# A change to a kernel

A Trainium2 kernel in Tile. Each change is traced through the code before it is run; then its result is given, and at the end why.

## The inputs

From the reference program:

~~~python
kernel_name = 'mk_gnn_resnorm_d4_gnn_r16_9bc49c'
~~~

The reference program's inputs, by name, type and shape:

~~~text
x: float32 [3125, 128]
src: int32 [50000]
dst: int32 [50000]
edge_attr_128: float32 [50000, 128]
edge_weight: float32 [50000]
L0_gnn_W1: float32 [128, 128]
L0_gnn_b1: float32 [128]
L0_gnn_W2: float32 [128, 128]
L0_gnn_b2: float32 [128]
L0_gnn_W3: float32 [128, 128]
L0_gnn_b3: float32 [128]
L1_gnn_weight_l: float32 [128, 128]
L1_gnn_weight_r: float32 [128, 128]
L1_gnn_att: float32 [1, 4, 32]
L1_gnn_bias: float32 [128]
L2_gnn_W_f: float32 [384, 128]
L2_gnn_b_f: float32 [128]
L2_gnn_W_s: float32 [384, 128]
L2_gnn_b_s: float32 [128]
L3_gnn_conv_W: float32 [10, 128, 128]
L3_gnn_conv_b: float32 [10, 128]
L3_gnn_ln_g: float32 [10, 128]
L3_gnn_ln_b: float32 [10, 128]
L3_gnn_res_W: float32 [128, 128]
L3_gnn_res_b: float32 [128]
L3_gnn_res_g: float32 [128]
L3_gnn_res_beta: float32 [128]
~~~

## The kernel

This version passes the check below. Parts that the changes do not touch are left out, as marked.

~~~python
import math
from contextlib import ExitStack
import concourse.bass as bass
import concourse.tile as tile
from concourse import mybir
from concourse._compat import with_exitstack
from concourse.masks import make_identity
F32 = mybir.dt.float32
I32 = mybir.dt.int32
BF16 = mybir.dt.bfloat16
AF = mybir.ActivationFunctionType
OP = mybir.AluOpType
AX = mybir.AxisListType
PSUM = bass.MemoryType.PSUM
DRAM = bass.MemoryType.DRAM
P = 128
D = 128
KC = 4
G = KC * P
ROWS = 7
BW = 464
CK = 5
LATE = 6
SC = 14
PASSES = ((20, 28, 4, 7, 5), (16, 20, 4, 5, 4), (12, 17, 0, 4, 3), (3, 12, 0, 3, 1), (0, 3, 0, 1, 0))
BELOW = ((20, 5), (16, 4), (12, 3), (3, 1))
FROM = ((17, 4),)
HALF = 4
BLOCKS = ((0, 4), (4, 4), (8, 3), (11, 3))
SE = SC * P
NEAR = 40
SPAN = SC + 2 * NEAR
HEADS, HD = 4, 32
HB = HD + 1
SW = HEADS * (HB + 1)
# ... lines 36 to 41 left out
def tile_gnn_stack(ctx: ExitStack, tc: tile.TileContext, a: dict, out: bass.AP):
    nc = tc.nc
    N = out.shape[0]
    NP = a["x"].shape[0]
    NT = NP // P
    NCH = a["dst_c"].shape[1]
    NG = NCH // KC
    NB = math.ceil(NT / 4)
    NBK = math.ceil(N / BW)
    L3 = a["L3_gnn_conv_W"].shape[0]
    assert max(NP * NP, NCH * P + HALF * NP * BW) < 1 << 24
    assert HALF < NBK <= 2 * HALF and NP <= NBK * BW
    const = ctx.enter_context(tc.tile_pool(name="const", bufs=1))
    keep = ctx.enter_context(tc.tile_pool(name="keep", bufs=1))
    dram = ctx.enter_context(tc.tile_pool(name="dram", bufs=1, space=DRAM))
    SPARE = NCH * P
    tables_adj = [(dram.tile([SPARE + (b1 - b0) * NP * BW, 1], F32, name=f"adj{b0}"), b0, b1)
                  for b0, b1 in ((0, HALF), (HALF, NBK))]
    def bank(b):
        table, b0, _ = tables_adj[b >= HALF]
        at = SPARE + (b - b0) * NP * BW
# ... lines 63 to 72 stand in the diff
    def row_bcast(pool, vec, n, name):
# ... lines 74 to 96 stand in the diff
        ve.tensor_single_scalar(outer, dst, lo * BW - 0.5, op=OP.is_lt)
        ve.tensor_single_scalar(step, dst, hi * BW - 0.5, op=OP.is_gt)
        ve.tensor_max(outer, outer, step)
# ... lines 100 to 115 stand in the diff
            for name in names:
                v = a[name]
                held[name] = pool.tile([P, ROWS * G], v.dtype, name=name)
                nc.sync.dma_start(held[name][:, :n], bass.AP(
                    tensor=v.tensor, offset=v.offset + g * G, ap=[[0, P], [1, n]]))
        at = (g % ROWS) * G
        return [held[name][:, at:at + G] for name in names]
    def follow(ins, before):
        tc.add_manual_dep(ins.ins, before.ins.name, ORDER, reason="their order")
    class InOrder:
        def __init__(self, engine):
            self.engine, self.last = engine, None
        def __getattr__(self, name):
            def issue(*args, **kwargs):
                ins = getattr(self.engine, name)(*args, **kwargs)
                if self.last:
                    follow(ins, self.last)
                self.last = ins
                return ins
            return issue
    writers = {}
    def after_writers(ins, table):
        for w in writers.get(table.name, ()):
            tc.add_manual_dep(ins.ins, w.ins.name, SYNC, reason="rows that it may have written")
        return ins
    def scatter(table, index, cols, values, add):
        group = []
        for j, c in enumerate(cols):
            s = after_writers(nc.gpsimd.indirect_dma_start(
                out=table[:], out_offset=bass.IndirectOffsetOnAxis(ap=index[:, c:c + 1], axis=0),
                in_=values(j), in_offset=None, **({"compute_op": OP.add} if add else {})), table)
            for w in group:
                tc.declare_no_dep(s.ins, w.ins, reason="other rows of the table")
            group.append(s)
        writers[table.name] = group
    def gather(to, table, index, c):
        after_writers(nc.gpsimd.indirect_dma_start(
            out=to, out_offset=None, in_=table[:NP, :],
            in_offset=bass.IndirectOffsetOnAxis(ap=index[:, c:c + 1], axis=0)), table)
    def table_rows(to, table):
        after_writers(nc.sync.dma_start(to, table[:NP, :].rearrange("(t p) d -> p t d", p=P)), table)
    def first_rows(pool, spare0, row_f, n, name):
        sp_i = pool.tile([P, n // KC, KC], I32, name=name + "_i")
        nc.gpsimd.iota(sp_i, pattern=[[0, n // KC], [P, KC]], base=spare0, channel_multiplier=1)
        d = pool.tile([P, n], F32, name=name)
        nc.vector.tensor_sub(d, sp_i.rearrange("p a b -> p (a b)"), row_f)
        return d
    NS = NCH // SC
    assert NCH % SC == 0
    first_i = keep.tile([1, NS + 1], I32, name="first_i")
    first_f = keep.tile([P, NS + 1], F32, name="first_f")
    iota_p = const.tile([P, 1], F32, name="iota_p")
    nc.gpsimd.iota(iota_p, pattern=[[0, 1]], base=0, channel_multiplier=1,
                   allow_small_or_imprecise_dtypes=True)
# ... lines 170 to 177 stand in the diff
            nc.sync.dma_start(first_i[:, 1:NS], bass.AP(
                tensor=dst.tensor, offset=dst.offset + SE, ap=[[0, 1], [SE, NS - 1]]))
            ones = one.tile([P, P], F32, name="ones")
            nc.vector.memset(ones, 1.0)
            spread = one.tile([P, NS + 1], F32, name="spread")
            nc.vector.memset(spread, 0.0)
            nc.vector.tensor_copy(spread[0:1], first_i)
            firsts = ps.tile([P, NS + 1], F32, name="firsts")
            nc.tensor.matmul(firsts, ones, spread, start=True, stop=True)
            nc.vector.tensor_copy(first_f, firsts)
            run = one.tile([P, NCH + NEAR], I32, name="run")
            nc.vector.memset(run, NP)
            nc.sync.dma_start(run[:P - 1, :], bass.AP(
                tensor=dst.tensor, offset=dst.offset, ap=[[NCH, P - 1], [1, NCH + NEAR]]))
            nc.sync.dma_start(run[P - 1:, :NCH], bass.AP(
                tensor=dst.tensor, offset=dst.offset + (P - 1) * NCH, ap=[[NCH, 1], [1, NCH]]))
            bad = one.tile([P, 3 + len(BELOW + FROM)], F32, name="bad")
            for i, (c, b) in enumerate(BELOW + FROM):
                nc.vector.tensor_single_scalar(bad[:, 3 + i:4 + i], first_f[:, c:c + 1], b * BW - 0.5,
                                               op=OP.is_gt if i < len(BELOW) else OP.is_lt)
            scr = one.tile([P, NCH], F32, name="scr")
            nc.vector.scalar_tensor_tensor(scr, run[:, :NCH], 0.0, run[:, 1:NCH + 1], op0=OP.add,
                                           op1=OP.is_gt, accum_out=bad[:, 0:1])
            nc.vector.tensor_tensor(scr, run[:, :NCH], run[:, NEAR:], op=OP.is_equal)
            nc.vector.scalar_tensor_tensor(scr, run[:, :NCH], float(N), scr, op0=OP.is_lt, op1=OP.mult,
                                           accum_out=bad[:, 2:3])
            nc.vector.scalar_tensor_tensor(scr[:, :NS], first_f[:, 1:], 1.0 - P, first_f[:, :NS],
                                           op0=OP.add, op1=OP.is_gt, accum_out=bad[:, 1:2])
            total = ps.tile([P, 3 + len(BELOW + FROM)], F32, name="total")
# ... lines 207 to 215 stand in the diff
            tc.tile_pool(name="build2", bufs=2) as b2,
            tc.tile_pool(name="build3", bufs=4) as b3,
            tc.tile_pool(name="build_ps", bufs=1, space=PSUM) as bps,
        ):
            blank = b1.tile([P, NCH], F32, name="blank")
# ... lines 221 to 233 stand in the diff
            nc.vector.tensor_single_scalar(lo_i, dst_i, P - 1, op=OP.bitwise_and)
            hi_i = b1.tile([P, NCH], I32, name="hi_i")
            nc.vector.tensor_single_scalar(hi_i, dst_i, P.bit_length() - 1, op=OP.logical_shift_right)
            lo = b1.tile([P, NCH], F32, name="lo")
            nc.vector.tensor_copy(lo, lo_i)
            hi = b1.tile([P, NCH], F32, name="hi")
            nc.vector.tensor_copy(hi, hi_i)
            before_d = b1.tile([P, NCH], F32, name="before_d")
            deg_ps = bps.tile([P, NT], F32, name="deg_ps")
            held = {}
            for g in range(NG):
                c0 = g * KC
                drow, srow, wrow = edge_rows(b2, g, held, ("dst_r", "src_r", "ew_r"))
                krow = b2.tile([P, G], F32, name="krow")
                nc.vector.scalar_tensor_tensor(krow, srow, float(NP), drow, op0=OP.mult, op1=OP.add)
                total = b3.tile([P, KC], F32, name="total")
                before = b3.tile([P, KC], F32, name="before")
                for j in range(KC):
                    kc = key[:, c0 + j:c0 + j + 1]
                    n = (j + 1) * P
                    scr = b2.tile([P, G], F32, name="scr")
                    nc.vector.scalar_tensor_tensor(scr[:, :G - j * P], krow[:, j * P:], kc, wrow[:, j * P:],
                                                   op0=OP.is_equal, op1=OP.mult,
# ... lines 257 to 265 left out
                for table, place, outer, away in places:
                    sp = b3.tile([P, KC], F32, name="sp")
                    nc.vector.tensor_max(sp, before, outer[:, c0:c0 + KC])
                    nc.vector.scalar_tensor_tensor(sp, sp, 0.5, away[:, c0:c0 + KC],
                                                   op0=OP.is_gt, op1=OP.mult)
                    at = b3.tile([P, KC], I32, name="at")
                    nc.vector.tensor_add(at, sp, place[:, c0:c0 + KC])
                    scatter(table, at, range(KC), lambda j: total[:, j:j + 1], True)
                ohl = b2.tile([P, KC, P], F32, name="ohl")
                nc.vector.tensor_tensor(ohl, iota_f[:, None, :].to_broadcast([P, KC, P]),
                                        lo[:, c0:c0 + KC, None].to_broadcast([P, KC, P]), op=OP.is_equal)
                nc.vector.tensor_mul(ohl, ohl, ew_c[:, c0:c0 + KC, None].to_broadcast([P, KC, P]))
                ohh = b2.tile([P, KC, NT], F32, name="ohh")
                nc.vector.tensor_tensor(ohh, iota_f[:, None, :NT].to_broadcast([P, KC, NT]),
                                        hi[:, c0:c0 + KC, None].to_broadcast([P, KC, NT]), op=OP.is_equal)
                for j in range(KC):
                    nc.tensor.matmul(deg_ps, ohl[:, j, :], ohh[:, j, :], start=(g == 0 and j == 0),
                                     stop=(g == NG - 1 and j == KC - 1))
            spare = first_rows(b1, NP, dst_f, NCH, "spare")
            nc.vector.scalar_tensor_tensor(spare, before_d, 0.5, spare, op0=OP.is_gt, op1=OP.mult)
            nc.vector.tensor_add(dst_w, spare, dst_f)
            deg = b1.tile([P, NT], F32, name="deg")
            nc.vector.tensor_scalar_add(deg, deg_ps, 1.0)
            root = b1.tile([P, NT], F32, name="root")
            nc.vector.tensor_scalar_max(root, deg, 1e-30)
            nc.scalar.activation(root, root, AF.Sqrt)
# ... lines 292 to 310 stand in the diff
                    nc.vector.memset(t, none)
                nc.sync.dma_start(t[p0:p1], bass.AP(tensor=v.tensor, offset=v.offset + e0 + p0 * C - left,
                                                    ap=[[C, p1 - p0], [1, left + C + W]]))
                if p0:
                    nc.sync.dma_start(t[:1, left:], bass.AP(tensor=v.tensor, offset=v.offset + e0,
                                                            ap=[[C, 1], [1, C + W]]))
                for p in range(p1, P):
                    n = left + NCH * P - e0 - p * C
# ... lines 319 to 331 stand in the diff
            def prepare(q):
                t = st[q]
                C, mid = t["C"], slice(W, W + t["C"])
                key = scratch.tile([P, W + C + W], F32, name=f"key{q}")
                ve.scalar_tensor_tensor(key, t["src"], float(NP), t["dst"], op0=OP.mult, op1=OP.add)
                both = ps.tile([P, 512], F32, name="both")
                ve.tensor_copy(both[:, :W + C], key[:, :W + C])
                ve.tensor_copy(both[:, 256:256 + C + W], t["ew"])
                same = scratch.tile([P, W, W + CM], BF16, name="same")[:, :, :W + C]
                ve.tensor_tensor(same, shifts(key, 1, W + C),
                                 both[:, None, :W + C].to_broadcast([P, W, W + C]), op=OP.is_equal)
                more = scratch.tile([P, W, CM], F32, name="more")[:, :, :C]
                ve.tensor_tensor(more, same[:, :, W:], shifts(both, 257, C), op=OP.mult)
                t["sum"] = ps.tile([P, 2, 256], F32, name="sum")
                for k in range(W):
                    pe_.matmul(t["sum"][:, 0, :C], ident, more[:, k, :], start=(k == 0), stop=(k == W - 1))
                for k in range(W):
                    pe_.matmul(t["sum"][:, 1, :C], ident_b, same[:, k, W - 1 - k:W - 1 - k + C],
                               start=(k == 0), stop=(k == W - 1))
                t["own"] = own = scratch.tile([P, C], F32, name=f"own{q}")
                ve.tensor_tensor(own, t["src"][:, mid], t["dst"][:, mid], op=OP.is_equal)
                ve.tensor_add(own, own, t["ew"][:, :C])
                dst = scratch.tile([P, C], F32, name=f"dst_f{q}")
                ve.tensor_copy(dst, t["dst"][:, mid])
                t["at"] = scratch.tile([P, C], F32, name=f"at_f{q}")
# ... lines 357 to 363 stand in the diff
                nc.gpsimd.iota(spare, pattern=[[1, C]], base=t["e0"], channel_multiplier=C)
                t["away"] = away = scratch.tile([P, C], F32, name=f"away{q}")
                ve.tensor_tensor(away, spare, t["at"], op=OP.subtract)
                part = scratch.tile([P, C], I32, name=f"lo{q}")
                ve.tensor_single_scalar(part, t["dst"][:, mid], P - 1, op=OP.bitwise_and)
                t["lo"] = scratch.tile([P, C], F32, name=f"lo_f{q}")
                ve.tensor_copy(t["lo"], part)
                part = scratch.tile([P, C], I32, name=f"hi{q}")
                ve.tensor_single_scalar(part, t["dst"][:, mid], P.bit_length() - 1, op=OP.logical_shift_right)
                t["hi"] = scratch.tile([P, C], F32, name=f"hi_f{q}")
                ve.tensor_copy(t["hi"], part)
            def settle(q):
                t = st[q]
                C = t["C"]
                total = pool.tile([P, C], F32, name=f"total{q}")
                ve.tensor_add(total, t["own"], t["sum"][:, 0, :C])
                ve.tensor_max(t["outer"], t["outer"], t["sum"][:, 1, :C])
                ve.scalar_tensor_tensor(t["away"], t["outer"], 0.5, t["away"], op0=OP.is_gt, op1=OP.mult)
                at = pool.tile([P, C], I32, name=f"at{q}")
                ve.tensor_add(at, t["away"], t["at"])
                self.total.append(total)
                self.at.append(at)
            groups = [(q, g) for q, (s0, s1, _, _, _) in enumerate(PASSES) for g in range(s1 - s0)]
            n_groups = len(groups)
            def degrees(n):
                q, g = groups[n]
                t, c = st[q], slice(g * SC, g * SC + SC)
                ohl = scratch.tile([P, SC, P], F32, name="ohl", bufs=2)
                ve.tensor_tensor(ohl, iota_ps[:, None, :].to_broadcast([P, SC, P]),
                                 t["lo"][:, c, None].to_broadcast([P, SC, P]), op=OP.is_equal)
                ohh = scratch.tile([P, SC, NT], F32, name="ohh", bufs=2)
                ve.tensor_tensor(ohh, iota_ps[:, None, :NT].to_broadcast([P, SC, NT]),
                                 t["hi"][:, c, None].to_broadcast([P, SC, NT]), op=OP.is_equal)
                ve.tensor_mul(ohh, ohh, t["inner"][:, c, None].to_broadcast([P, SC, NT]))
                for i in range(SC):
                    pe_.matmul(deg_ps, ohl[:, i, :], ohh[:, i, :], start=(n == 0 and i == 0),
                               stop=(n == n_groups - 1 and i == SC - 1))
            n = 0
            for q in range(len(PASSES)):
                prepare(q)
                while groups[n][0] <= q and n < 4 * q + 4:
                    degrees(n)
                    n += 1
                settle(q)
            for n in range(n, n_groups):
                degrees(n)
            deg = scratch.tile([P, NT], F32, name="deg")
            ve.tensor_scalar_add(deg, deg_ps, 1.0)
            root = scratch.tile([P, NT], F32, name="root")
            ve.tensor_scalar_max(root, deg, 1e-30)
# ... lines 414 to 420 stand in the diff
                table, b0, _ = tables_adj[lo >= HALF]
                for c in range(self.at[q].shape[1]):
                    s = nc.gpsimd.indirect_dma_start(
                        out=table[:SPARE + (hi - b0) * NP * BW, :],
                        out_offset=bass.IndirectOffsetOnAxis(ap=self.at[q][:, c:c + 1], axis=0),
                        in_=self.total[q][:, c:c + 1], in_offset=None)
                    tc.declare_no_dep(s.ins, group="rows", reason="other rows of the table")
                    tc.add_to_no_dep_group("rows", s.ins)
                    self.last = (self.last + [s])[-8:]
                for i in range(whole, hi):
                    self.ready[i] = self.last
        def after(self, load, b):
            tc.declare_no_dep(load.ins, group="rows", keep=[s.ins for s in self.ready[b]],
                              reason="it waits for those of its bank")
            for s in self.ready[b]:
                tc.add_manual_dep(load.ins, s.ins.name, SYNC, reason="columns that it wrote")
    def tiles4(b):
        return 4 * b, min(NT, 4 * b + 4)
    def norm_factors(pool, u, name):
        mv = pool.tile([P, NT, 2], F32, name=name + "_mv")
        for t in range(NT):
# ... lines 442 to 452 left out
    def layernorm_x(pool, u):
        mv, rs = norm_factors(pool, u, "ln")
        for t in range(NT):
            normalize(x[:, t, :], u, mv, rs, t)
    def bc(v, n):
        return v[:, None, :].to_broadcast([P, n, v.shape[-1]])
    def scaled(to, of, t0, t1):
        nc.vector.tensor_mul(to[:, t0:t1, :], of[:, t0:t1, :],
                             dinv[:, t0:t1, None].to_broadcast([P, t1 - t0, D]))
    def transposed_x(pool, ps):
        xT = pool.tile([P, NP], F32, name="xT")
        for b in range(NB):
            t0, t1 = tiles4(b)
            pt = ps.tile([P, 4, P], F32, name="xT_ps", bufs=2)
            for t in range(t0, t1):
                nc.tensor.transpose(pt[:, t - t0, :], x[:, t, :], ident)
            nc.vector.tensor_copy(xT[:, t0 * P:t1 * P],
                                  pt[:, :t1 - t0, :].rearrange("p a b -> p (a b)"))
        return xT
    class Convolutions:
        def __init__(self, one, stream, ps, resident, built=None):
            self.one, self.stream, self.ps, self.built = one, stream, ps, built
            self.aggT = one.tile([P, NP], F32, name="aggT")
# ... lines 476 to 483 stand in the diff
        def load(self, pool, name, b, j):
            k = pool.tile([P, CK, BW], F32, name=name)
            w = min(BW, N - b * BW)
            load = after_writers(nc.sync.dma_start(k[:, :, :w], bank(b)[:, j * CK:(j + 1) * CK, :w]),
                                 tables_adj[b >= HALF][0])
            if self.built:
                self.built.after(load, b)
            return k
        def finish(self):
            if self.late:
                self.late()
                self.late = None
        def __call__(self, xs, w, done):
            for b in reversed(range(NBK)):
                if self.built:
                    self.built.scatter(b)
                c0, c1 = b * BW, min(N, b * BW + BW)
# ... lines 501 to 513 stand in the diff
                if b % 2:
                    nc.vector.tensor_copy(self.aggT[:, c0:c1], acc[:, :c1 - c0])
                else:
                    nc.scalar.activation(self.aggT[:, c0:c1], acc[:, :c1 - c0], AF.Copy)
                def late(t0=-(-c0 // P), t1=-(-c1 // P)):
                    po = self.ps.tile([P, 4, D], F32, name="po", bufs=3)
                    for t in range(t0, t1):
                        nc.tensor.matmul(po[:, t - t0, :], self.aggT[:, t * P:(t + 1) * P], w,
                                         start=True, stop=True)
                    done(po[:, :t1 - t0, :], t0, t1)
                self.late = late
    def dinv_rows(t0, t1):
        return dinv[:, t0:t1, None].to_broadcast([P, t1 - t0, D])
    def times_dinv_plus(to, sums, bias, t0, t1):
        for t in range(t0, t1):
            nc.vector.scalar_tensor_tensor(to[:, t - t0, :], sums[:, t - t0, :], dinv[:, t:t + 1], bias,
                                           op0=OP.mult, op1=OP.add)
    def norm(rows, v, n):
        mv = rows.tile([P, 4, 2], F32, name="mv")
        for t in range(n):
            st = rows.tile([P, 6], F32, name="st", bufs=4)
# ... lines 535 to 545 left out
    def l0(built=None):
        with (
            tc.tile_pool(name="l0", bufs=1) as one,
            tc.tile_pool(name="l0_rows", bufs=3) as rows,
            tc.tile_pool(name="l0_adj", bufs=4) as stream,
            tc.tile_pool(name="l0_ps", bufs=1, space=PSUM) as ps,
# ... lines 552 to 574 left out
    def l1():
        with (
            tc.tile_pool(name="l1", bufs=1) as one,
            tc.tile_pool(name="l1_rows", bufs=2) as two,
            tc.tile_pool(name="l1_ahead", bufs=3) as ahead,
        ):
            left = dram.tile([NP, D], F32, name="left")
            right = dram.tile([NP, D], F32, name="right")
            table = dram.tile([NP + G, SW], F32, name="table")
# ... lines 584 to 593 left out
            with tc.tile_pool(name="l1_ps0", bufs=2, space=PSUM) as ps:
# ... lines 595 to 602 left out
            with (
                tc.tile_pool(name="l1_ps_e", bufs=1, space=PSUM) as ps_e,
                tc.tile_pool(name="l1_ps_s", bufs=2, space=PSUM) as ps_s,
# ... lines 606 to 685 left out
    def l2():
        with (
            tc.tile_pool(name="l2", bufs=1) as one,
            tc.tile_pool(name="l2_rows", bufs=2) as two,
            tc.tile_pool(name="l2_ahead", bufs=3) as ahead,
        ):
# ... lines 692 to 705 left out
            with tc.tile_pool(name="l2_ps0", bufs=2, space=PSUM) as ps:
# ... lines 707 to 715 left out
            with (
                tc.tile_pool(name="l2_ps_z", bufs=2, space=PSUM) as ps_z,
                tc.tile_pool(name="l2_ps_s", bufs=2, space=PSUM) as ps_s,
            ):
                held = {}
                eaT = None
                for g in range(NG):
# ... lines 723 to 728 left out
                    e0 = (g % ROWS) * G
# ... lines 730 to 758 left out
                    add = ahead.tile([P, KC, D], F32, name="add")
# ... lines 760 to 766 left out
        st = pool.tile([P, 6], F32, name="st")
# ... lines 768 to 788 left out
    def first_of(s):
        return nc.values_load(first_i[0:1, s:s + 1], engines=(mybir.EngineType.SP,), min_val=0,
                              max_val=N - 1, skip_runtime_bounds_check_because="a destination")
    def window_shifts(pool):
        apart = pool.tile([P, P], F32, name="apart")
        nc.vector.tensor_scalar(apart, iota_f, iota_p, -1.0, op0=OP.subtract, op1=OP.mult)
        step = pool.tile([P, NS], F32, name="step")
# ... lines 796 to 798 left out
    def l1_sorted():
        with (
            tc.tile_pool(name="s1", bufs=1) as one,
            tc.tile_pool(name="s1_rows", bufs=2) as two,
            tc.tile_pool(name="s1_ahead", bufs=3) as ahead,
        ):
            right = dram.tile([NP, D], F32, name="s1_right")
            left = dram.tile([NP + P, 3, D], BF16, name="s1_left")
# ... lines 807 to 828 left out
            wide = one.tile([P, NS, SPAN + 2], I32, name="wide")
# ... lines 830 to 856 left out
            apart, step = window_shifts(one)
            with tc.tile_pool(name="s1_ps0", bufs=2, space=PSUM) as ps:
# ... lines 859 to 875 left out
            with (
                tc.tile_pool(name="s1_ps_z", bufs=3, space=PSUM) as ps_z,
                tc.tile_pool(name="s1_ps_e", bufs=2, space=PSUM) as ps_e,
                tc.tile_pool(name="s1_ps_s", bufs=1, space=PSUM) as ps_s,
                tc.tile_pool(name="s1_ps_w", bufs=1, space=PSUM) as ps_w,
            ):
                tables = nc.scalar.preload_act_table_set("natural_log_exp_and_others")
                follow(tables, evict)
                pe_, ve, ac, sp = map(InOrder, (nc.tensor, nc.vector, nc.scalar, nc.sync))
                ac.last = tables
                iota_ps = ps_w.tile([P, P], F32, name="iota_ps")
                ve.tensor_copy(iota_ps, iota_f)
                st = [{} for _ in range(NS)]
                def load(s):
                    t = st[s]
                    t["first"] = first_of(s)
                    t["hl"] = two.tile([P, 3, D], BF16, name="hl")
                    sp.dma_start(t["hl"], left[bass.ds(t["first"], P)])
                    t["drow"] = two.tile([P, SE], BF16, name="drow")
                    sp.dma_start(t["drow"], bass.AP(tensor=local.tensor, offset=local.offset + s * SE,
                                                    ap=[[0, P], [1, SE]]))
                    t["xj"] = one.tile([P, SC, D], F32, name="xj", bufs=6)
                    for c in range(SC):
                        gather(t["xj"][:, c, :], right, src_o, s * SC + c)
                    t["pe"] = ps_e.tile([P, SC * HEADS], F32, name="pe")
# ... lines 901 to 940 left out
                def place(s, b):
# ... lines 942 to 985 left out
                def rows(s):
# ... lines 987 to 1041 left out
    def l2_sorted():
        with (
            tc.tile_pool(name="s2", bufs=1) as one,
            tc.tile_pool(name="s2_rows", bufs=2) as two,
            tc.tile_pool(name="s2_ahead", bufs=3) as ahead,
        ):
# ... lines 1048 to 1081 left out
            apart, step = window_shifts(one)
            with tc.tile_pool(name="s2_ps0", bufs=2, space=PSUM) as ps:
# ... lines 1084 to 1094 left out
            with (
                tc.tile_pool(name="s2_ps_z", bufs=3, space=PSUM) as ps_z,
                tc.tile_pool(name="s2_ps_s", bufs=1, space=PSUM) as ps_s,
            ):
                tables = nc.scalar.preload_act_table_set("natural_log_exp_and_others")
                follow(tables, evict)
                pe_, ve, ac, sp = map(InOrder, (nc.tensor, nc.vector, nc.scalar, nc.sync))
                ac.last = tables
                iota_ps = ps_s.tile([P, P], F32, name="iota_ps")
# ... lines 1104 to 1106 left out
                def load(s):
                    t = st[s]
                    t["first"] = first_of(s)
                    t["td"] = two.tile([P, 3, 2 * D], BF16, name="td")
                    sp.dma_start(t["td"], to_dst[bass.ds(t["first"], P)])
                    t["xw"] = two.tile([P, D], F32, name="xw")
                    sp.dma_start(t["xw"], before[bass.ds(t["first"], P)])
                    t["zj"] = ahead.tile([P, SC, 2 * D], F32, name="zj")
                    for j in range(SC):
                        gather(t["zj"][:, j, :], to_src, src_i, s * SC + j)
                def load_block(s, b):
                    t, (j0, n) = st[s], BLOCKS[b]
                    e0 = s * SE + j0 * P
# ... lines 1120 to 1166 left out
                def place(s, b):
# ... lines 1168 to 1184 left out
                def rows(s):
# ... lines 1186 to 1228 left out
    def l3():
        with (
            tc.tile_pool(name="l3", bufs=1) as one,
            tc.tile_pool(name="l3_rows", bufs=2) as rows,
            tc.tile_pool(name="l3_adj", bufs=3) as stream,
            tc.tile_pool(name="l3_ps", bufs=1, space=PSUM) as ps,
        ):
# ... lines 1236 to 1254 left out
            for b in range(NB):
                t0, t1 = tiles4(b)
                pt = ps.tile([P, 4, P], F32, name="acc", bufs=3)
# ... lines 1258 to 1261 left out
                po = ps.tile([P, 4, D], F32, name="po", bufs=3)
                for t in range(t0, t1):
                    nc.tensor.matmul(po[:, t - t0, :], xT[:, t - t0, :], wr, start=True, stop=True)
                v = rows.tile([P, 4, D], F32, name="v")[:, :t1 - t0, :]
# ... lines 1266 to 1268 left out
            for i in range(L3):
                bias, gain, beta = three_rows([a[f"L3_gnn_{n}"][i] for n in ("conv_b", "ln_g", "ln_b")])
                def done(sums, t0, t1, i=i, bias=bias, gain=gain, beta=beta):
                    n = t1 - t0
                    v = rows.tile([P, 4, D], F32, name="v")[:, :n, :]
                    times_dinv_plus(v, sums, bias, t0, t1)
                    norm_gelu(v, gain, beta, n)
                    if i < L3 - 1:
                        nc.vector.tensor_mul(conv.xs[(i + 1) % 2][:, t0:t1, :], v, dinv_rows(t0, t1))
                        return
                    nc.vector.tensor_add(v, v, x[:, t0:t1, :])
                    mv, rs = norm(rows, v, n)
                    y = rows.tile([P, 4, D], F32, name="y")
                    subtract_scale(y, v, mv, rs, n)
                    for t in range(t0, t1):
                        m = min(P, N - t * P)
# ... lines 1285 to 1297 stand in the diff
        l3()
    with sorted_edges.Else():
        writers.clear()
        build()
        l0()
        l1()
        l2()
        l3()
def kernel(**inputs):
    import numpy as np
    import concourse.bacc as bacc
    from concourse.bass_utils import run_bass_kernel_spmd as run
    given = {name: np.asarray(v) for name, v in inputs.items()}
    n, e = given["x"].shape[0], given["src"].shape[0]
    n_pad = (n // P + 1) * P
    e_pad = -(-e // G) * G
    src, dst, ew, ea = (given.pop(k) for k in ("src", "dst", "edge_weight", "edge_attr_128"))
    src, dst = (np.concatenate([v, np.full(e_pad - e, n_pad - 1, v.dtype)]) for v in (src, dst))
    ew = np.concatenate([ew, np.zeros(e_pad - e, ew.dtype)])
    ea = np.concatenate([ea, np.zeros((e_pad - e, D), ea.dtype)])
    given["x"] = np.concatenate([given["x"], np.zeros((n_pad - n, D), given["x"].dtype)])
    given["ea_t"] = ea.T
    for name, v in (("src", src), ("dst", dst), ("ew", ew)):
# ... lines 1321 to 1333 left out
~~~

## The check

Each version is built for the chip and then run in the instruction-level simulator with its race detector on. The run must end, and the outputs must be finite and agree with the reference within bounds. A version can fail by a data race, a semaphore race, a deadlock, NaN or inf, wrong values, a read of memory that it has not written, or a refusal by the build. The simulator fills memory that was never written with NaN and refuses most reads of bytes that still belong to an earlier tile. Tile gives a tile its slot at its first write; tiles of one tag take their slots in the order in which the code first writes them, while other ready work may be reordered; a deadlock over slots is found when the kernel is built.

## Change 1, to the kernel above

~~~diff
--- before.py
+++ after.py
@@ -63,10 +63,6 @@
         return table[at:at + NP * BW, :].rearrange("(t p c) o -> p t (c o)", p=P, c=BW)
     ident = const.tile([P, P], F32, name="ident")
     make_identity(nc, ident)
-    earlier = const.tile([P, G], F32, name="earlier")
-    nc.vector.memset(earlier, 1.0)
-    nc.gpsimd.affine_select(out=earlier, in_=earlier, pattern=[[-1, G]], base=G - P - 1,
-                            channel_multiplier=1, compare_op=OP.is_ge, fill=0.0)
     iota_f = const.tile([P, P], F32, name="iota_f")
     nc.gpsimd.iota(iota_f, pattern=[[1, P]], base=0, channel_multiplier=0,
                    allow_small_or_imprecise_dtypes=True)
@@ -74,23 +70,21 @@
         t = pool.tile([P, n], F32, name=name)
         nc.scalar.dma_start(t, bass.AP(tensor=vec.tensor, offset=vec.offset, ap=[[0, P], [1, n]]))
         return t
-    def fill():
-        lines = const.tile([P, 2 * BW + P], F32, name="lines")
-        nc.vector.memset(lines, 0.0)
-        nc.vector.tensor_copy(lines[:, BW:BW + P], ident)
-        for b in reversed(range(NBK)):
-            c0, rows = b * BW, bank(b)
-            t0, t1 = c0 // P, min(NT, (c0 + BW - 1) // P + 1)
-            for q0, q1 in ((0, t0), (t1, NT)):
-                if q1 > q0:
-                    nc.scalar.dma_start(rows[:, q0:q1], lines[:, None, :BW].to_broadcast([P, q1 - q0, BW]))
-            for t in range(t0, t1):
-                at = BW - (t * P - c0)
-                nc.scalar.dma_start(rows[:, t], lines[:, at:at + BW])
-    def adj_index(ve, at, step, src, dst, table, lo, hi, outer):
+    def fill(pool, banks):
+        wide = NP - P + NBK * BW
+        eye = pool.tile([P, wide], F32, name="eye")
+        nc.gpsimd.memset(eye, 0.0)
+        nc.gpsimd.tensor_copy(eye[:, NP - P:NP], ident)
+        for b in banks:
+            v = eye[:, b * BW:b * BW + BW]
+            nc.scalar.dma_start(bank(b), bass.AP(tensor=v.tensor, offset=v.offset,
+                                                 ap=[v.ap[0], [P, NT], [1, BW]]))
+    def adj_index(ve, at, hi_i, step, src, dst, table, lo, hi, outer):
         b0 = tables_adj[table][1]
-        ve.scalar_tensor_tensor(at, src, float(BW), dst, op0=OP.mult, op1=OP.add)
-        ve.tensor_scalar_add(at, at, float(SPARE - b0 * BW + (lo - b0) * BW * (NP - 1)))
+        ve.tensor_single_scalar(hi_i, src, P.bit_length() - 1, op=OP.logical_shift_right)
+        ve.scalar_tensor_tensor(at, hi_i, -2.0 * P, src, op0=OP.mult, op1=OP.add)
+        ve.scalar_tensor_tensor(at, at, float(BW), dst, op0=OP.mult, op1=OP.add)
+        ve.tensor_scalar_add(at, at, float(SPARE + (NP - P) * BW - b0 * BW + (lo - b0) * BW * (NP - 1)))
         for b in range(lo + 1, hi):
             ve.tensor_scalar(step, dst, b * BW - 0.5, float(BW * (NP - 1)), op0=OP.is_gt, op1=OP.mult)
             ve.tensor_add(at, at, step)
@@ -100,16 +94,16 @@
     dst_i = keep.tile([P, NCH], I32, name="dst_i")
     src_i = keep.tile([P, NCH], I32, name="src_i")
     ew_c = keep.tile([P, NCH], F32, name="ew_c")
-    nc.sync.dma_start(dst_i, a["dst_c"])
-    nc.scalar.dma_start(src_i, a["src_c"])
-    nc.sync.dma_start(ew_c, a["ew_c"])
     dst_f = keep.tile([P, NCH], F32, name="dst_f")
-    nc.vector.tensor_copy(dst_f, dst_i)
     dst_w = keep.tile([P, NCH], I32, name="dst_w")
     x = keep.tile([P, NT, D], F32, name="x")
-    nc.scalar.dma_start(x, a["x"].rearrange("(t p) d -> p t d", p=P))
     dinv = keep.tile([P, NT], F32, name="dinv")
-    fill()
+    def load_edges():
+        nc.sync.dma_start(dst_i, a["dst_c"])
+        nc.scalar.dma_start(src_i, a["src_c"])
+        nc.sync.dma_start(ew_c, a["ew_c"])
+        nc.vector.tensor_copy(dst_f, dst_i)
+        nc.scalar.dma_start(x, a["x"].rearrange("(t p) d -> p t d", p=P))
     def edge_rows(pool, g, held, names):
         if g % ROWS == 0:
             n = min(ROWS, NG - g) * G
@@ -170,8 +164,8 @@
     def stretches():
         dst = a["dst_r"]
         with (
-            tc.tile_pool(name="sorted", bufs=1) as one,
-            tc.tile_pool(name="sorted_ps", bufs=1, space=PSUM) as ps,
+            tc.tile_pool(name="sorted", bufs=1, side="right") as one,
+            tc.tile_pool(name="sorted_ps", bufs=1, space=PSUM, side="right") as ps,
         ):
             nc.vector.memset(first_i, 0)
             nc.vector.memset(first_i[:, NS:], N - 1)
@@ -207,9 +201,9 @@
             nc.tensor.matmul(total, ones, bad, start=True, stop=True)
             count = one.tile([P, 1], F32, name="count")
             nc.vector.tensor_reduce(count, total, axis=AX.X, op=OP.add)
-            yes = one.tile([P, 1], I32, name="yes")
+            yes = keep.tile([P, 1], I32, name="yes")
             nc.vector.tensor_single_scalar(yes, count, 0.5, op=OP.is_lt)
-            return nc.values_load(yes[0:1, 0:1], min_val=0, max_val=1)
+            return yes[0:1, 0:1]
     def build():
         with (
             tc.tile_pool(name="build1", bufs=1) as b1,
@@ -221,13 +215,19 @@
             nc.vector.memset(blank, 0.0)
             key = b1.tile([P, NCH], F32, name="key")
             nc.vector.scalar_tensor_tensor(key, src_i, float(NP), dst_i, op0=OP.mult, op1=OP.add)
+            fill(b1, reversed(range(HALF)))
+            earlier = b1.tile([P, G], F32, name="earlier")
+            nc.vector.memset(earlier, 1.0)
+            nc.gpsimd.affine_select(out=earlier, in_=earlier, pattern=[[-1, G]], base=G - P - 1,
+                                    channel_multiplier=1, compare_op=OP.is_ge, fill=0.0)
             places = []
             for i, (table, t0, t1) in enumerate(tables_adj):
                 nc.sync.dma_start(table[:SPARE, :].rearrange("(p c) o -> p (c o)", p=P), blank)
                 place = b1.tile([P, NCH], F32, name=f"place{i}")
                 outer = b1.tile([P, NCH], F32, name=f"outer{i}")
                 step = b1.tile([P, NCH], F32, name="step")
-                adj_index(nc.vector, place, step, src_i, dst_f, i, t0, t1, outer)
+                hi_i = b1.tile([P, NCH], I32, name="hi_of_src")
+                adj_index(nc.vector, place, hi_i, step, src_i, dst_f, i, t0, t1, outer)
                 away = first_rows(b1, 0, place, NCH, f"away{i}")
                 places.append((table, place, outer, away))
             lo_i = b1.tile([P, NCH], I32, name="lo_i")
@@ -292,19 +292,16 @@
             nc.vector.reciprocal(root, root)
             nc.vector.scalar_tensor_tensor(dinv, deg, 0.0, root, op0=OP.is_gt, op1=OP.mult)
     class SortedBuild:
-        def __init__(self, pool, scratch, ps):
+        def __init__(self, early):
             self.at, self.total, self.ready, self.last = [], [], {}, []
+            self.passes = list(enumerate(PASSES))
+            self.st = [self.load(early, 0)]
+        def load(self, pool, q):
             W = NEAR - 1
-            pe_, ve = InOrder(nc.tensor), InOrder(nc.vector)
-            iota_ps = ps.tile([P, P], F32, name="iota_b")
-            ve.tensor_copy(iota_ps, iota_f)
-            ident_b = scratch.tile([P, P], BF16, name="ident_b")
-            ve.tensor_copy(ident_b, ident)
-            deg_ps = ps.tile([P, NT], F32, name="deg_ps")
-            CM = SC * max(s1 - s0 for s0, s1, _, _, _ in PASSES)
-            st = []
-            def window(v, name, e0, C, left, none):
-                t = scratch.tile([P, left + C + W], v.dtype, name=f"{name}{len(st)}")
+            s0, s1, lo, hi, _ = PASSES[q]
+            C, e0 = SC * (s1 - s0), SE * s0
+            def window(v, name, left, none):
+                t = pool.tile([P, left + C + W], v.dtype, name=f"{name}{q}")
                 p0 = 1 if e0 < left else 0
                 p1 = next(p for p in range(P, 0, -1) if e0 + p * C + W <= NCH * P)
                 if p0 or p1 < P:
@@ -319,13 +316,18 @@
                     nc.sync.dma_start(t[p:p + 1, :n], bass.AP(
                         tensor=v.tensor, offset=v.offset + e0 + p * C - left, ap=[[C, 1], [1, n]]))
                 return t
-            for s0, s1, lo, hi, _ in PASSES:
-                C, e0 = SC * (s1 - s0), SE * s0
-                t = {"C": C, "e0": e0, "banks": (lo, hi)}
-                t["src"] = window(a["src_r"], "src_w", e0, C, W, -1)
-                t["dst"] = window(a["dst_r"], "dst_w", e0, C, W, 0)
-                t["ew"] = window(a["ew_r"], "ew_w", e0, C, 0, 0.0)
-                st.append(t)
+            return {"C": C, "e0": e0, "banks": (lo, hi), "src": window(a["src_r"], "src_w", W, -1),
+                    "dst": window(a["dst_r"], "dst_w", W, 0), "ew": window(a["ew_r"], "ew_w", 0, 0.0)}
+        def prepare(self, pool, scratch, ps):
+            W, st = NEAR - 1, self.st
+            st += [self.load(scratch, q) for q in range(1, len(PASSES))]
+            pe_, ve = InOrder(nc.tensor), InOrder(nc.vector)
+            iota_ps = ps.tile([P, P], F32, name="iota_b")
+            ve.tensor_copy(iota_ps, iota_f)
+            ident_b = scratch.tile([P, P], BF16, name="ident_b")
+            ve.tensor_copy(ident_b, ident)
+            deg_ps = ps.tile([P, NT], F32, name="deg_ps")
+            CM = SC * max(s1 - s0 for s0, s1, _, _, _ in PASSES)
             def shifts(t, start, L):
                 v = t[:, start:start + L]
                 return bass.AP(tensor=v.tensor, offset=v.offset, ap=[v.ap[0], [1, W], [1, L]])
@@ -357,7 +359,8 @@
                 t["outer"] = scratch.tile([P, C], F32, name=f"outer{q}")
                 step = scratch.tile([P, C], F32, name=f"step{q}")
                 lo, hi = t["banks"]
-                adj_index(ve, t["at"], step, t["src"][:, mid], dst, int(lo >= HALF), lo, hi, t["outer"])
+                hi_i = scratch.tile([P, C], I32, name=f"hi_src{q}")
+                adj_index(ve, t["at"], hi_i, step, t["src"][:, mid], dst, int(lo >= HALF), lo, hi, t["outer"])
                 t["inner"] = inner = scratch.tile([P, C], F32, name=f"inner{q}")
                 ve.scalar_tensor_tensor(inner, t["outer"], 0.5, t["ew"][:, :C], op0=OP.is_lt, op1=OP.mult)
                 spare = scratch.tile([P, C], I32, name=f"spare{q}")
@@ -414,7 +417,6 @@
             nc.scalar.activation(root, root, AF.Sqrt)
             ve.reciprocal(root, root)
             ve.scalar_tensor_tensor(dinv, deg, 0.0, root, op0=OP.is_gt, op1=OP.mult)
-            self.passes = list(enumerate(PASSES))
         def scatter(self, b):
             while b not in self.ready:
                 q, (_, _, lo, hi, whole) = self.passes.pop(0)
@@ -476,8 +478,7 @@
             nc.vector.memset(self.aggT[:, N:], 0.0)
             self.xs = [one.tile([P, NT, D], F32, name=f"xs{i}") for i in range(2)]
             self.kept, self.late = {}, None
-            self.keeps = [(b, j) for j in reversed(range(NT // CK))
-                          for b in reversed(range(NBK))][:resident]
+            self.keeps = [(b, j) for j in range(NT // CK) for b in reversed(range(NBK))][:resident]
             if not built:
                 for b, j in self.keeps:
                     self.kept[b, j] = self.load(one, f"adj{b}_{j}", b, j)
@@ -501,13 +502,13 @@
                 acc = self.ps.tile([P, 512], F32, name="acc", bufs=3)
                 for n, t in enumerate(reversed(range(NT))):
                     if n % CK == 0:
-                        j = t // CK
+                        j = n // CK
                         k = self.kept.get((b, j))
                         if k is None and (b, j) in self.keeps:
                             k = self.kept[b, j] = self.load(self.one, f"adj{b}_{j}", b, j)
                         if k is None:
                             k = self.load(self.stream, "adj_k", b, j)
-                    nc.tensor.matmul(acc[:, :c1 - c0], xs[:, t, :], k[:, t % CK, :c1 - c0],
+                    nc.tensor.matmul(acc[:, :c1 - c0], xs[:, t, :], k[:, n % CK, :c1 - c0],
                                      start=(n == 0), stop=(n == NT - 1))
                     if n == LATE:
                         self.finish()
@@ -1285,13 +1286,21 @@
                         nc.sync.dma_start(out[t * P:t * P + m, :], y[:m, t - t0, :])
                 conv(conv.xs[i % 2], wc[:, i, :], done)
             conv.finish()
-    with tc.If(stretches() == 1) as sorted_edges:
+    with tc.tile_pool(name="early", bufs=1) as early:
+        flag = stretches()
+        built = SortedBuild(early)
+        with tc.tile_pool(name="eye", bufs=1, side="right") as pool:
+            fill(pool, reversed(range(HALF, NBK)))
+        load_edges()
+        flag = nc.values_load(flag, min_val=0, max_val=1)
+    with tc.If(flag == 1) as sorted_edges:
         with tc.tile_pool(name="sb", bufs=1) as one:
             with (
                 tc.tile_pool(name="sb_scratch", bufs=1) as scratch,
                 tc.tile_pool(name="sb_ps", bufs=1, space=PSUM) as ps,
             ):
-                built = SortedBuild(one, scratch, ps)
+                fill(scratch, reversed(range(HALF)))
+                built.prepare(one, scratch, ps)
             l0(built)
         l1_sorted()
         l2_sorted()
~~~

### Trace

1. The hunks in order.
- `earlier` leaves `const` and is made inside `build`, pool `b1`.
- `fill(pool, banks)` is new: one tile `eye` of `[P, wide]`, one DMA per bank. `adj_index` gains `hi_i` and a new row formula.
- The edge and `x` loads move into `load_edges()`; the global `fill()` goes.
- The pools `sorted` and `sorted_ps` get `side="right"`.
- `yes` moves to `keep`; `stretches` returns the access pattern.
- `build` calls `fill(b1, reversed(range(HALF)))` and adds `hi_of_src`.
- `SortedBuild` splits into `__init__`, `load` and `prepare`; the windows of pass 0 go to pool `early`, the rest to `scratch`.
- `hi_src{q}` is added; `self.passes` moves up.
- `keeps` runs j upward; `j = n // CK` and `k[:, n % CK]` replace the forms in t.
- The tail: `early` and `eye` pools before the `If`, `fill(scratch, ...)` and `built.prepare` inside it.

2. Shapes. `PASSES` ends at stretch 28, so NS = 28 and NCH = 14·28 = 392, SPARE = 392·128 = 50176. `PASSES` names banks up to 7, so NBK = 7 and NP ≤ 3248. The convolution loop needs NT divisible by CK = 5, and NBK = 7 needs N > 2784, which gives NT = 25, NP = 3200. Then wide = 3072 + 3248 = 6320 floats, 25280 bytes per partition.

3. Is the fill in bounds? The source is `eye[p, b*BW + 128*t' + c]`, with `ap=[v.ap[0], [P, NT], [1, BW]]`. The largest column is 6·464 + 128·24 + 463 = 6319, the last one of the tile. The step of 128 elements is shorter than the row of 6320, so it stays inside the partition. The source repeats, which the Trainium skill, "DMA: Bandwidth & Descriptors", allows; the destination names each element once. `nc.gpsimd.memset(eye, 0.0)` writes every byte first, and each Q7 core copies onto its own partitions.

4. Where does the identity land? A one stands at column 3072 + p, so b·464 + c = 3072 − 128t' + p = 128(24 − t') + p. Table block t' holds the diagonal of node block 24 − t'. For t' = 0, p = 0: dst 3072, bank 6, c = 288. For t' = 24, p = 5: dst 5, bank 0, c = 5. The table is block-reversed.

5. Does `adj_index` follow? With src = 128h + p: `at = -256h + src = p − 128h`, and the constant adds `(NP - P) * BW`, so the row is p + 128(24 − h). For src = 0 the row is 3072 (t' = 24); for src = 3199 it is 127 (t' = 0); for src = 1600, h = 12, p = 64, row 1600. This agrees with step 4. The bank terms `BW * (NP - 1)` are unchanged. Before the constant is added the intermediates lie within ±1.5M, and the later values stay at about 50176 + 4·3200·464 ≈ 6.0M or less, exact in fp32. The shift goes I32 to I32. `mid` excludes the margins that hold the −1 filler in the first window; in the last pass of edges e0 = 35840, C = 112, e0 + 128·112 = 50176, so every `mid` column is loaded.

6. The matmul loop. n = 0 has t = 24, j = 0, slot 0, table block 0, node block 24. n = 7 has t = 17, j = 1, slot 2, table block 7, node block 17. n = 24 has t = 0, j = 4, slot 4, table block 24, node block 0. `xs[:, t, :]` meets the right rows on each trip, and `keeps` now starts at j = 0, the chunk used first.

7. Is every bank filled on both paths? Banks 6, 5, 4 are filled before the `If`; banks 3 to 0 inside each branch. The scatters and fills touch the same DRAM tile, which Tile tracks. `declare_no_dep(..., group="rows")` removes edges only against members of the group, which are the scatters, so the edges to the fill DMAs, and from them to `load`, remain. In `build`, the fill is traced before the first scatter. No gap there.

8. Moved reads. `stretches` reads `a["dst_r"]` from DRAM, not `dst_i`; `load(early, 0)` reads DRAM too. `load_edges()` writes `dst_i`, `src_i`, `ew_c`, `dst_f` and `x` before the `If`. `earlier` is written in `build` before the edge loop; its readers lie in lines left out. `yes` sits in `keep`, which stays open through `values_load`.

9. Who owns the windows of pass 0? `built = SortedBuild(early)` runs `self.st = [self.load(early, 0)]`, which makes `src_w0` [128, 39+112+39], `dst_w0` of the same shape and `ew_w0` [128, 151] in pool `early`. The block `with tc.tile_pool(name="early", bufs=1) as early:` ends after `flag = nc.values_load(...)`. The first reads come later, inside the `If`: `prepare(0)` runs `ve.scalar_tensor_tensor(key, t["src"], float(NP), t["dst"], ...)` and `ve.tensor_copy(both[:, 256:256 + C + W], t["ew"])`. The pool has closed by then. No line copies the three tiles to `keep` or `scratch`, and `st += [... for q in range(1, len(PASSES))]` does not reload pass 0.

10. What happens to those bytes? `early` is on the default side, directly after `const` and `keep`; it needs 760 + 760 + 604 bytes before padding. `sorted` and `eye` are on the right side. After it closes, `sb` and `sb_scratch` open on the default side, and `sb` can take the same range. `sb` holds `total{q}` and `at{q}`, 112·4 bytes each for q = 0, written in `settle(0)` after `prepare(0)`; `scratch` tiles such as `eye` and `src_w1` are written before it. So the reads are of tiles of a closed pool, either refused when traced or run on a range handed to other tiles. The Trainium skill does not say how a use after a pool closes is treated.

11. Which comes first? Tracing precedes simulation. A tile's release depends on all its accessors, and here accessors are traced after the pool's exit and in another control block than the writes, so a release made at the exit cannot cover them. Should releases instead be formed over the whole trace, the tiles would live at least until `prepare(0)` has read them, and new pools on their bytes would wait for them; a `scratch` write such as `key0` waiting on that release would be a cycle found at the build.

12. Remaining places. `scratch` grows by 25280 bytes for `eye` and about 1.6 KB for `hi_src`; `b1` by 25280 + 2048 + 1568; `const` loses `lines` and `earlier`. The totals cannot be formed from the printed lines. PSUM use is unchanged in size. `side="right"` appears in no earlier line of the kernel.

13. Forecast. Index arithmetic, fill and matmul order agree with each other. The one fault, present on every schedule, is the read of `src_w0`, `dst_w0` and `ew_w0` after `early` has closed. It is met during tracing, so a refusal by the build is the likeliest first failure; a read of bytes owned by another tile in the simulator ranks second, a slot deadlock third, and a pass is possible only if the tiles outlive their pool.

Verdict before the run: the build refuses it (chance of passing: 17 in 100).

### Result

The version deadlocked.

~~~text
DeadlockException: Deadlock detected!
  line 1340, in kernel: with tile.TileContext(nc) as tc:
~~~

## Trying a fix

Steps 9 and 11 found it: `early` closes before `prepare(0)` reads `src_w0`, `dst_w0` and `ew_w0`. The `DeadlockException`, raised at line 1340 where `tile.TileContext(nc)` stands, fits step 11's case that "new pools on their bytes would wait for them". The pool must outlive both branches; `ctx` supplies that, as for `keep`.

~~~diff
--- before.py
+++ after.py
@@ -1287,11 +1287,11 @@
                 conv(conv.xs[i % 2], wc[:, i, :], done)
             conv.finish()
-    with tc.tile_pool(name="early", bufs=1) as early:
-        flag = stretches()
-        built = SortedBuild(early)
-        with tc.tile_pool(name="eye", bufs=1, side="right") as pool:
-            fill(pool, reversed(range(HALF, NBK)))
-        load_edges()
-        flag = nc.values_load(flag, min_val=0, max_val=1)
+    early = ctx.enter_context(tc.tile_pool(name="early", bufs=1))
+    flag = stretches()
+    built = SortedBuild(early)
+    with tc.tile_pool(name="eye", bufs=1, side="right") as pool:
+        fill(pool, reversed(range(HALF, NBK)))
+    load_edges()
+    flag = nc.values_load(flag, min_val=0, max_val=1)
     with tc.If(flag == 1) as sorted_edges:
         with tc.tile_pool(name="sb", bufs=1) as one:
~~~

With `early` open, no tile in `sb` or `sb_scratch` can wait for the bytes of `src_w0`, so the cycle is gone. The pool holds about 2.1 KB during every layer, less than the 6272 bytes that `const` lost with `lines` and `earlier`. The remaining risk is a second deadlock behind the first, or `sb_scratch` not fitting with its 25280-byte `eye`; the index arithmetic was checked by the trace. Chance of passing: 77 in 100.

The patched version passed the check.

The run confirms that keeping `early` open ends the deadlock, and shows no second fault; the patched version was not run on a chip. It cures the fault and adds no order. It gives up about 2.1 KB per partition through every layer. Only `built.prepare`, in the sorted branch, reads the three windows, so here the pool had to outlive that call.

## Why change 1 failed

The rule that decides is Tile's: a tile's release waits for all its accessors, and an `If` body is scheduled as one unit that cannot interleave with anything outside it. A release outside the `If` that waits for readers inside it therefore cannot come before tiles of the body that need its bytes. Before the change all windows lived in `scratch`, which stayed open across every reader. The message names no tile. The patch changes only the lifetime of `early`, and its pass ties the deadlock to that lifetime; neither run shows which tiles of the body were given its bytes.

On a chip. The build stops while the instructions are being ordered, so no program exists and nothing reaches a chip.

The trace in hindsight. Steps 9 and 10 found the fault; the form of failure was misranked. Step 10's "either refused when traced or run on a range handed to other tiles" left out the third outcome, the deadlock that came. Step 13 said "It is met during tracing, so a refusal by the build is the likeliest first failure" and put "a slot deadlock third". It assumed, without a printed line or page, that a use after a pool closes is refused when traced. The message shows that scheduling was what stopped.

Step 11 held the mechanism, "a `scratch` write such as `key0` waiting on that release would be a cycle found at the build", but treated it as the fallback, although releases depend on all accessors. Its claim that "a release made at the exit cannot cover them" does not fit the result: a release that left out the later readers would have had nothing inside the `If` to wait for.

Step 12's "about 1.6 KB" for `hi_src` is (112 + 56 + 70 + 126 + 42)·4 = 1624 bytes and holds. Step 13's "The one fault" was borne out: the patched version, which mends only the lifetime of `early`, passed.

To carry over. When loads are hoisted ahead of a `tc.If` into their own pool, check that the pool's block encloses the last reader inside the branch. If it closes first and pools inside the branch can take its range, expect a deadlock at scheduling, not a refusal at tracing.
